# A change to a kernel

A Trainium2 kernel in raw Bass. Each change is traced through the code before it is run; then its result is given, and at the end why.

## The inputs

From the reference program:

~~~python
kernel_name = 'mk_seq_postln_d1_jaxref_r8_a51fd0'
~~~

The reference program's inputs, by name, type and shape:

~~~text
L0_attn_x: float32 [4, 1024, 128]
L0_attn_w_aq: float32 [128, 8, 128]
L0_attn_w_ak: float32 [128, 8, 128]
L0_attn_w_av: float32 [128, 8, 128]
L0_attn_w_ao: float32 [8, 128, 128]
L0_ffn_w1_w: float32 [512, 128]
L0_ffn_w1_s: float32 [512]
L0_ffn_w2_w: float32 [512, 128]
L0_ffn_w2_s: float32 [512]
L0_ffn_h1_w: float32 [512, 512]
L0_ffn_h1_s: float32 [512]
L0_ffn_h2_w: float32 [512, 512]
L0_ffn_h2_s: float32 [512]
L0_ffn_w3_w: float32 [128, 512]
L0_ffn_w3_s: float32 [128]
~~~

## The kernel

This version passes the check below. Parts that the changes do not touch are left out, as marked.

~~~python
from contextlib import ExitStack
import concourse.bass as bass
import numpy as np
from concourse import mybir
F32 = mybir.dt.float32
F32R = mybir.dt.float32r
BF16 = mybir.dt.bfloat16
I32 = mybir.dt.int32
ACT = mybir.ActivationFunctionType
ALU = mybir.AluOpType
AX = mybir.AxisListType
B, T, M = 4, 1024, 128
H, D = 8, 128
HID = 512
P = 128
BANK = 512
HEADS = B * H
PAIRS_OF = H // 2
PAIRS = HEADS // 2
NI = T // P
CHUNKS = T // BANK
TOKENS = B * T
BLOCKS = TOKENS // P
HT = HID // P
EPS = 1e-5
FFN_AT = (0, HID, 2 * HID, (2 + HT) * HID, (2 + 2 * HT) * HID)
FFN_COLS = FFN_AT[4] + HT * M
SCORE_SCALE = 1.0 / D
MASKED = -1e30
QH, QL, KH, KL = range(4)
ROPE_TILES = [(0, 0), (1, 0), (0, 1), (1, 1)]
QK_STEP = ((0, 0, 2, 2),) * 2
PRODUCT_STEP = ((0, 1, 2, 2),) * 2
SUM_STEP = ((2, 2, 4, 5), (2, 2, 4, 6))
HIGH_STEP = ((3, 3, 5, 6), (3, 3, 6, 8))
LOW_STEP = ((3, 4, 6, 7), (3, 4, 7, 8))
V_STEP = (4, 5, 6, 7)
PV0_PIECES = ({6: range(0, 2), 7: range(2, 4)}, {5: range(0, 2), 6: range(2, 4)})
PV1_PIECES = {1: range(0, 2), 2: range(2, 4), 3: range(4, 8)}
ADD0_STEP, ADD1_STEP = 0, 4
X_STEPS = (5, 7)
X_HIGH_STEPS, X_LOW_STEPS = (3, 5), (0, 1)
FILLS_OF = [1 if i < 4 else 2 for i in range(NI)]
FIRST_FILL = [sum(FILLS_OF[:i]) for i in range(NI)]
NT = sum(FILLS_OF)
MASK_COLS = BANK
def score_layout(ib):
    width = (ib + 1) * P
    return width, width if ib < 4 else max(2 * P, width - BANK)
NQK, NV = len(QK_STEP[0]), len(V_STEP)
PV_BANK = 7
FILL_BANKS = ((4, 6, 3, 5, 5, 6, 5, 6, 1, 5, 3, 4), (5, 5, 3, 4, 6, 4, 5, 6, 4, 1, 6, 3))
QK_BANKS = ((1, 5, 4, 6), (6, 4, 6, 5))
V_BANKS = (4, 4, 6, 1)
def plan_banks():
    uses = {}
    for off in range(2):
        for s in range(NI):
            ib, tile_off = (s + 2) % NI, off + (s + 2) // NI
            first = 2 * (ib % 2)
            uses["s", tile_off, ib] = [first, first + 1] if ib >= 4 else [first]
            for nth in range(FIRST_FILL[s], FIRST_FILL[s] + FILLS_OF[s]):
                uses["t", off, nth] = [FILL_BANKS[off][nth]]
            for j in range(NQK):
                if QK_STEP[off][j] == s:
                    uses["qk", off + 1, j] = [QK_BANKS[off][j]]
            for c in range(NV):
                if V_STEP[c] == NI * off + s:
                    uses["v", 0, c] = [V_BANKS[c]]
    return uses
USES = plan_banks()
ORDER = list(USES)
def build(nc, xT, x_tok, w_q, w_k, w_vT, w_o, rope, ident_in, mask_in, f1, f2, g1, g2, f3, scales, out):
    qk_split = nc.dram_tensor("qk_split", (H, P, 4, P), F32, kind="Internal").ap()
    v_split = nc.dram_tensor("v_split", (H // 2, P, 2, 2 * P), F32, kind="Internal").ap()
    ctx = ExitStack()
    with ctx:
        def sem(name):
            return ctx.enter_context(nc.semaphore(name))
        rT = ctx.enter_context(nc.sbuf_tensor("rT", [P, TOKENS], F32))
        ident = ctx.enter_context(nc.sbuf_tensor("ident", [P, P], F32))
        ffn_raw = ctx.enter_context(nc.sbuf_tensor("ffn_raw", [P, FFN_COLS], F32))
# ... lines 83 to 85 left out
def run(nc, outer, sem, rT, ident, qk_split, v_split, xT, w_q, w_k, w_vT, w_o, rope_in, ident_in, mask_in,
        ffn_raw, ffn_weights, ffn_loaded, x_tok, scales_in, out):
    ctx = outer.enter_context(ExitStack())
    def sb(name, shape, dt=F32, where=ctx):
        return where.enter_context(nc.sbuf_tensor(name, shape, dt))
# ... lines 91 to 110 left out
    pT = [sb("pT0", [P, 2, 4, BANK], F32R), pT1]
    probs = sb("probs", [P, 4, T])
    neg_max = sb("neg_max", [P, 2 * NI])
    row_sum = sb("row_sum", [P, 2 * NI])
    inv_sum = sb("inv_sum", [P, 2 * NI])
    ctx.close()
    ffn.place_tensors()
    psum = outer.enter_context(nc.psum_tensor("psum", [P, 8 * BANK], F32))
# ... lines 119 to 121 left out
    VO_BANKS = (3, PV_BANK)
    assert not taken & set(VO_BANKS)
    def vo_ps(half):
        return psum[:, VO_BANKS[half] * BANK:(VO_BANKS[half] + 1) * BANK]
    weight_parts = ((slice(0, 2), w_stage), (slice(2, H), qk_parts))
    qk_loaded = [sem("qk_loaded0"), sem("qk_loaded1")]
    vo_loaded, masks_loaded, rope_loaded = sem("vo_loaded"), sem("masks_loaded"), [sem("rope_loaded0"), sem("rope_loaded1")]
    x_loaded = [sem(f"x_loaded{b}") for b in range(B)]
    qk_high, qk_low, x_high, x_low = sem("qk_w_high"), sem("qk_w_low"), sem("x_high"), sem("x_low")
    vo_ready, vo_high, vo_low = sem("vo_ready"), sem("vo_high"), sem("vo_low")
    w_saved, warm_zero = sem("w_saved"), sem("warm_zero")
    mask_zero = sem("mask_zero")
    W_SAVED = 16 * (H + PAIRS_OF)
    mask_written = (sem("mask_written"), NI)
    scores_opened = sem("scores_opened")
    scores_ready = (sem("scores_ready"), NI)
    max_ready = (sem("max_ready"), NI)
    exp_done = (sem("exp_done"), NI)
    inv_ready = (sem("inv_ready"), NI)
    probs_ready = (sem("probs_ready"), NI)
    t_filled = (sem("t_filled"), NT)
    t_high = (sem("t_high"), NT)
    t_low = (sem("t_low"), NT)
    qk_projected = (sem("qk_projected"), NQK)
    cos_done = (sem("cos_done"), 4)
    sin_done = (sem("sin_done"), 4)
    rope_done = (sem("rope_done"), 4)
    rope_high = (sem("rope_high"), 4)
    rope_low = (sem("rope_low"), 4)
    v_projected = (sem("v_projected"), NV)
    v_high = (sem("v_high"), NV)
    v_low = (sem("v_low"), NV)
    pv_done = (sem("pv_done"), CHUNKS)
    pv_added = (sem("pv_added"), CHUNKS)
    swap_done = [(sem(f"swap_done{j}"), 32) for j in range(NQK)]
    w_staged = [(sem("w_staged0"), 16), (sem("w_staged1"), 16)]
    wv_staged = sem("wv_staged")
    pool_passed = sem("pool_passed")
    ffn.use_psum(psum, (pv_added[0], HEADS * CHUNKS))
    def score_row(ib):
        width, near = score_layout(ib)
        first = BANK - near if ib >= 4 else 0
        return score_ps[:, ib % 2, first:first + width]
    def masked_piece(ib):
        return score_row(ib)[:, :score_layout(ib)[1]]
    def prob_block(ib, jb):
        width, near = score_layout(ib)
        at = (jb * P + near) % width
        return probs[:, ib % 4, at:at + P]
    def number(head):
        return 2 * head[0] + head[1]
    def step_on(head, by):
        return head[0], head[1] + by
    def parity(head):
        return head[1] % 2
    def exists(head):
        n = number(head)
        return not isinstance(n, int) or 0 <= n < HEADS
    def wait_for(eng, signal, head, nth):
        semaphore, each = signal
        if exists(head):
            eng.wait_ge(semaphore, each * number(head) + nth + 1)
    def wait_for_pair(eng, signal, pair, nth):
        if not isinstance(pair, int) or pair >= 0:
            eng.wait_ge(signal[0], signal[1] * pair + nth + 1)
    def wait_for_swap(eng, head, tile):
        if exists(head):
            eng.wait_ge(swap_done[tile][0], 32 * number(head) + 32)
    def earlier(head, nth, by, each):
        return step_on(head, (nth - by) // each), (nth - by) % each
    def run_pairs(eng, body):
        for s in range(NI):
            body((-1, 1), s, 0)
        for b in range(B):
            steps(b, 0, body)
            with eng.Fori(1, PAIRS_OF - (b == B - 1)) as hp:
                steps(b, hp, body)
        steps(B - 1, PAIRS_OF - 1, body)
        for s in range(NI):
            body((PAIRS, 0), s, B)
    def steps(b, hp, body):
        for off in range(2):
            for s in range(NI):
                body((PAIRS_OF * b + hp, off), s, b)
    def rope_tasks(head, s, steps):
        found = []
        for j in range(NQK):
            for later in range(2):
                if steps[(head[1] - later) % 2][j] == s + NI * later and exists(step_on(head, 1 - later)):
                    found.append((step_on(head, 1 - later), j))
        return found
    def v_tasks(head, s):
        return [c for c in range(NV) if V_STEP[c] == NI * head[1] + s and exists(head)]
    def is_last(head):
        return isinstance(head[0], int) and number(head) == HEADS - 1
    def wait_for_stages(eng):
        last = (PAIRS - 1, 1)
        wait_for(eng, cos_done, last, NQK - 1)
        wait_for(eng, rope_low, last, NQK - 1)
        wait_for_pair(eng, v_projected, PAIRS - 1, NV - 1)
    def is_first(head):
        return isinstance(head[0], int) and number(head) == 0
    def before_first(head):
        return isinstance(head[0], int) and head[0] < 0
    def odd_of_batch(head, b):
        return isinstance(head[0], int) and number(head) == H * b + 1 and b < B - 1
    def pair_exists(pair):
        return not isinstance(pair, int) or 0 <= pair < PAIRS
    def bank(*use):
        return psum[:, USES[use][0] * BANK:(USES[use][0] + 1) * BANK]
    def wait_for_banks(pe, pair, *use):
        for b in USES[use]:
            at, back = ORDER.index(use), pair
            while True:
                at -= 1
                if at < 0:
                    at, back = len(ORDER) - 1, back - 1
                if isinstance(back, int) and back < -1:
                    break
                kind, off, nth = ORDER[at]
                if (b in USES[ORDER[at]] and kind == "qk" and nth < CHUNKS and isinstance(back, int)
                        and number((back, off)) == HEADS):
                    ffn.wait_for_first_r(pe, nth)
                    break
                if b not in USES[ORDER[at]] or not (pair_exists(back) if kind == "v" else exists((back, off))):
                    continue
                if kind == "v":
                    wait_for_pair(pe, v_low, back, nth)
                else:
                    signal = {"t": t_low, "qk": cos_done, "s": exp_done}[kind]
                    wait_for(pe, signal, (back, off), nth)
                break
    def split_products(out_ap, left, right, first, last, onto_mask=False):
        terms = ((0, 0), (0, 1), (1, 0))
        for i, (a, b) in enumerate(terms):
            ins = nc.tensor.matmul(out_ap, left[a], right[b], start=first and i == 0, stop=last and i == 2,
                                   skip_group_check=onto_mask)
        return ins
    with nc.Block() as block:
        @block.sync
        def _(sp):
# ... lines 263 to 268 left out
            def swap_halves(head):
                for j in range(NQK):
                    wait_for(sp, sin_done, head, j)
                    for lo, hi in ((0, 64), (64, 0)):
                        sp.dma_start(swapped[lo:lo + 64, j], by_sin[hi:hi + 64, j]).then_inc(swap_done[j][0], 16)
            def stage_pair(b, hp):
                pair = PAIRS_OF * b + hp
                dynamic = not isinstance(hp, int)
                for q in range(2):
                    head = (pair, q)
# ... lines 279 to 282 left out
                    if q == 0:
                        wait_for_pair(sp, v_projected, pair - 1, NV - 1)
                        sp.dma_start(wv_stage[:].bitcast(F32),
                                     v_split[bass.ds(sp.snap(hp + 0), 1)].rearrange("o p k d -> p (o k) d") if dynamic
                                     else v_split[hp]).then_inc(wv_staged, 16)
                    swap_halves(head)
            def values_of(pair):
                return v_parts[:, :, 2 * pair * P:2 * (pair + 1) * P].bitcast(F32)
            def weights_of(n):
                return (w_stage[:, n] if n < 2 else qk_parts[:, n - 2]).bitcast(F32)
            def first_batch_pair(pair):
                if pair == 1:
                    sp.wait_ge(w_saved, 3 * 16)
                for q in range(2):
                    head, n = (pair, q), 2 * pair + q
                    if pair > 0:
# ... lines 299 to 301 left out
                        if q == 0:
                            wait_for_pair(sp, v_projected, pair - 1, NV - 1)
                            sp.dma_start(wv_stage[:].bitcast(F32), values_of(pair)).then_inc(wv_staged, 16)
                    swap_halves(head)
# ... lines 306 to 325 left out
            ffn.load_tokens(sp)
            ffn.sync_program(sp)
        @block.tensor
        def _(pe):
            def scores(head, ib):
                wait_for(pe, rope_low, head, 1 if ib < 4 else 3)
                pair, off = head if ("s", head[1], ib) in USES else (head[0] - 1, head[1] + 2)
                wait_for_banks(pe, pair, "s", off, ib)
                q, k = ([qk[:, parity(head), which, part] for part in range(2)] for which in range(2))
                left = [a[:, ib * P:(ib + 1) * P] for a in q]
                width, near = score_layout(ib)
                if width > near:
                    split_products(score_row(ib)[:, near:], left, [a[:, :width - near] for a in k], True, True)
                wait_for(pe, mask_written, head, ib)
                last = split_products(masked_piece(ib), left, [a[:, width - near:width] for a in k], False, True,
                                      onto_mask=True)
                last.then_inc(scores_ready[0], 1)
            def transpose_probs(head, ib):
                wait_for(pe, probs_ready, head, ib)
                for f in range(FILLS_OF[ib]):
                    nth = FIRST_FILL[ib] + f
                    wait_for_banks(pe, head[0], "t", head[1], nth)
                    for jb in range(4 * f, min(4 * f + 4, ib + 1)):
                        last = nc.tensor.transpose(bank("t", head[1], nth)[:, (jb % 4) * P:(jb % 4 + 1) * P],
                                                   prob_block(ib, jb), ident[:])
                    last.then_inc(t_filled[0], 1)
            def project_qk(running, nth):
                head = step_on(running, 1)
                if nth == 0:
                    pe.wait_ge(w_staged[parity(head)][0], 16 * (head[0] + head[1] // 2) + 16)
                    pe.wait_ge(x_low, CHUNKS * (number(head) // H) + CHUNKS)
                wait_for_banks(pe, running[0], "qk", head[1], nth)
                w = w_stage[:, parity(head)]
                which, c = ROPE_TILES[nth]
                batch_parity = number(head) // H % 2
                if isinstance(batch_parity, int):
                    x = x_moving[:, batch_parity].rearrange("p a t -> p (a t)")
                    x = [x[:, part * T + c * BANK:part * T + (c + 1) * BANK] for part in range(2)]
                else:
                    x = x_moving[:].rearrange("p b a t -> p (b a t)")
# ... lines 366 to 368 left out
            def project_v(pair, b, nth):
                if nth == 0:
                    pe.wait_ge(wv_staged, 16 * pair + 16)
                wait_for_banks(pe, pair, "v", 0, nth)
                for i in range(2):
                    t0 = (2 * nth + i) * P
                    last = split_products(bank("v", 0, nth)[:, i * 2 * P:(i + 1) * 2 * P],
                                          [x_moving[:, b % 2, part, t0:t0 + P] for part in range(2)],
                                          (wv_stage[:, 0], wv_stage[:, 1]), True, True)
                last.then_inc(v_projected[0], 1)
            def attend(head, chunk, key_blocks):
                if key_blocks[0] == 0:
                    wait_for(pe, t_low, head, NT - 2 if chunk else 3)
                    pair = head[0] + head[1] // 2
                    wait_for_pair(pe, v_low, pair, NV - 1 if chunk else 1)
                    wait_for(pe, pv_added, *earlier(head, chunk, 1, CHUNKS))
                if 4 in key_blocks:
                    wait_for(pe, t_low, head, NT - 1)
                for jb in key_blocks:
                    i0 = max(0, jb * P - chunk * BANK)
                    last = split_products(pv_ps[:, i0:], [vals[:, part, jb, parity(head)] for part in range(2)],
                                          [pT[chunk][:, part, jb, i0:] for part in range(2)],
                                          jb == 0, jb == 4 * chunk + 3)
                if key_blocks[-1] == 4 * chunk + 3:
                    last.then_inc(pv_done[0], 1)
            def step(head, s, b):
# ... lines 395 to 406 left out
                if is_first(head) and s == 1:
                    pe.wait_ge(vo_low, 2)
                if exists(ahead):
                    scores(ahead, (s + 2) % NI)
                if s == 6 and head[1] and exists(head):
                    attend(head, 0, PV0_PIECES[1][s])
                if exists(head):
                    transpose_probs(head, s)
                for target, j in rope_tasks(head, s, QK_STEP):
                    project_qk(step_on(target, -1), j)
                if is_last(head) and s == 0:
                    for c in range(CHUNKS):
                        wait_for_banks(pe, head[0], "qk", 2, c)
                        ffn.turn_first_r(pe, c, bank("qk", 2, c))
                for c in v_tasks(head, s):
                    project_v(head[0], b, c)
                if s in PV0_PIECES[head[1]] and exists(head) and not (s == 6 and head[1]):
                    attend(head, 0, PV0_PIECES[head[1]][s])
                if s in PV1_PIECES and exists(step_on(head, -1)):
                    attend(step_on(head, -1), 1, PV1_PIECES[s])
                if is_last(step_on(head, -1)) and s == 2:
# ... lines 428 to 433 left out
        def _(act):
# ... lines 435 to 443 left out
            def high_of_x(b, c):
                part = slice(c * BANK, (c + 1) * BANK)
                act.wait_ge(x_loaded[b], 16)
                if b >= 2 and c == 0:
                    act.wait_ge(v_projected[0], NV * PAIRS_OF * (b - 1))
                nc.scalar.activation(x_moving[:, b % 2, 0, part], raw_x[b][:, part], ACT.Copy).then_inc(x_high, 1)
            def high_of_weights(nth):
                act.wait_ge(qk_loaded[nth], 32)
                heads, parts = weight_parts[nth]
                raw_q, raw_k = (raw_w[:, i].rearrange("p (h d) -> p h d", h=H)[:, heads] for i in range(2))
                nc.scalar.activation(parts[:, :, QH], raw_q, ACT.Copy, scale=SCORE_SCALE).then_inc(qk_high, 1)
                nc.scalar.activation(parts[:, :, KH], raw_k, ACT.Copy).then_inc(qk_high, 1)
# ... lines 456 to 458 left out
            def exponentiate(head, ib):
                n = parity(head) * NI + ib
                wait_for(act, max_ready, head, ib)
                old_head, old = earlier(head, ib, 4, NI)
                wait_for(act, t_filled, old_head, FIRST_FILL[old] + FILLS_OF[old] - 1)
                width = (ib + 1) * P
                nc.scalar.activation(probs[:, ib % 4, :width], score_row(ib), ACT.Exp,
                                     bias=neg_max[:, n:n + 1], accum_out=row_sum[:, n:n + 1]).then_inc(exp_done[0], 1)
            def write_mask(head, ib):
                wait_for(act, exp_done, *earlier(head, ib, 2, NI))
                near = score_layout(ib)[1]
                nc.scalar.activation(masked_piece(ib), mask[:, MASK_COLS - near:], ACT.Copy).then_inc(mask_written[0], 1)
            def transposed_high(head, ib):
                chunk = ib // 4
                if ib % 4 == 0:
                    wait_for(act, pv_done, step_on(head, -1), chunk)
                for f in range(FILLS_OF[ib]):
                    nth = FIRST_FILL[ib] + f
                    n_blocks = min(4, ib + 1 - 4 * f)
                    wait_for(act, t_filled, head, nth)
                    nc.scalar.activation(
                        pT[chunk][:, 0, 4 * f:4 * f + n_blocks, (ib % 4) * P:(ib % 4 + 1) * P],
                        bank("t", head[1], nth)[:, :n_blocks * P].rearrange("p (j i) -> p j i", i=P),
                        ACT.Copy).then_inc(t_high[0], 1)
            def roped_high(head, j):
                which, c = ROPE_TILES[j]
                wait_for(act, rope_done, head, j)
                if j == 0:
                    wait_for(act, scores_ready, step_on(head, -2), NI - 1)
                nc.scalar.activation(qk[:, parity(head), which, 0, c * BANK:(c + 1) * BANK], swapped[:, j],
                                     ACT.Copy).then_inc(rope_high[0], 1)
            def values_high(pair, nth):
                wait_for_pair(act, v_projected, pair, nth)
                if nth == 0:
                    wait_for(act, pv_done, (pair, -1), 1)
                nc.scalar.activation(vals[:, 0, 2 * nth:2 * nth + 2].rearrange("p j q m -> p (j q m)"),
                                     bank("v", 0, nth), ACT.Copy).then_inc(v_high[0], 1)
            def step(head, s, b):
# ... lines 497 to 500 left out
                if before_first(head) and s == 2:
                    high_of_weights(1)
                if before_first(head) and s == 4:
                    act.wait_ge(scores_opened, 2)
                    act.wait_ge(vo_ready, 1)
                    for half in range(2):
                        nc.scalar.activation(v_parts[:, 0, half * BANK:(half + 1) * BANK], vo_ps(half),
                                             ACT.Copy).then_inc(vo_high, 1)
                if odd_of_batch(head, b) and b == 0 and s in X_STEPS:
                    high_of_x(b + 1, X_STEPS.index(s))
                if odd_of_batch(step_on(head, 1), b) and b > 0 and s in X_HIGH_STEPS:
                    high_of_x(b + 1, X_HIGH_STEPS.index(s))
                if is_first(head) and s == 4:
                    act.wait_ge(qk_low, 2)
                if exists(ahead):
                    exponentiate(ahead, (s + 1) % NI)
                if exists(step_on(head, (s + 3) // NI)):
                    write_mask(step_on(head, (s + 3) // NI), (s + 3) % NI)
                for target, j in rope_tasks(head, s, HIGH_STEP):
                    roped_high(target, j)
                if exists(head):
                    transposed_high(head, s)
                if is_last(head) and s == NI - 1:
                    ffn.load_silu(act)
                for c in v_tasks(head, s):
                    values_high(head[0], c)
                if is_last(head) and s >= 1:
                    if s == 1:
                        wait_for_stages(act)
                    ffn.weights_high(act, s - 1)
            run_pairs(act, step)
            ffn.scalar_program(act)
        @block.vector
        def _(dve):
            def low_of_x(b, c):
                part = slice(c * BANK, (c + 1) * BANK)
                dve.wait_ge(x_high, CHUNKS * b + c + 1)
                nc.vector.tensor_tensor(x_moving[:, b % 2, 1, part], raw_x[b][:, part],
                                        x_moving[:, b % 2, 0, part].bitcast(F32), ALU.subtract).then_inc(x_low, 1)
            def raw_of(which, heads):
                return raw_w[:, which].rearrange("p (h d) -> p h d", h=H)[:, heads]
            def first_low_of_weights():
                heads, parts = weight_parts[0]
                dve.wait_ge(qk_high, 1)
                nc.vector.scalar_tensor_tensor(parts[:, :, QL], raw_of(0, heads), SCORE_SCALE,
                                               parts[:, :, QH].bitcast(F32), ALU.mult, ALU.subtract)
                dve.wait_ge(qk_high, 2)
                nc.vector.tensor_tensor(parts[:, :, KL], raw_of(1, heads), parts[:, :, KH].bitcast(F32),
                                        ALU.subtract).then_inc(qk_low, 1)
                dve.wait_ge(qk_low, 1)
                for buffer in range(2):
                    dve.sem_inc(w_staged[buffer][0], 16)
            def low_of_queries():
                heads, parts = weight_parts[1]
                dve.wait_ge(qk_high, 3)
                nc.vector.scalar_tensor_tensor(parts[:, :, QL], raw_of(0, heads), SCORE_SCALE,
                                               parts[:, :, QH].bitcast(F32), ALU.mult, ALU.subtract)
            def low_of_keys():
                heads, parts = weight_parts[1]
                dve.wait_ge(qk_high, 4)
                nc.vector.tensor_tensor(parts[:, :, KL], raw_of(1, heads), parts[:, :, KH].bitcast(F32),
                                        ALU.subtract).then_inc(qk_low, 1)
            def low_of_values(half):
                part = slice(half * BANK, (half + 1) * BANK)
                dve.wait_ge(vo_high, half + 1)
                nc.vector.tensor_tensor(v_parts[:, 1, part], vo_ps(half), v_parts[:, 0, part].bitcast(F32),
                                        ALU.subtract).then_inc(vo_low, 1)
# ... lines 568 to 570 left out
            def negative_max(head, ib):
                n = parity(head) * NI + ib
                wait_for(dve, scores_ready, head, ib)
                nc.vector.tensor_reduce(neg_max[:, n:n + 1], score_row(ib), AX.X, ALU.max,
                                        negate=True).then_inc(max_ready[0], 1)
            def inverse_sum(head, ib):
                n = parity(head) * NI + ib
                wait_for(dve, exp_done, head, ib)
                nc.vector.reciprocal(inv_sum[:, n:n + 1], row_sum[:, n:n + 1]).then_inc(inv_ready[0], 1)
            def transposed_low(head, ib):
                chunk = ib // 4
                for f in range(FILLS_OF[ib]):
                    nth = FIRST_FILL[ib] + f
                    n_blocks = min(4, ib + 1 - 4 * f)
                    high, low = (pT[chunk][:, part, 4 * f:4 * f + n_blocks, (ib % 4) * P:(ib % 4 + 1) * P]
                                 for part in range(2))
                    wait_for(dve, t_high, head, nth)
                    nc.vector.tensor_tensor(
                        low, bank("t", head[1], nth)[:, :n_blocks * P].rearrange("p (j i) -> p j i", i=P),
                        high.bitcast(F32), ALU.subtract).then_inc(t_low[0], 1)
            def rope_products(head, j):
                c = ROPE_TILES[j][1]
                projected = bank("qk", 1 if parity(head) else 2, j)
                if is_first(head):
                    dve.wait_ge(rope_loaded[c], 16)
                wait_for(dve, qk_projected, head, j)
                wait_for_swap(dve, step_on(head, -1), j)
                wait_for(dve, rope_low, step_on(head, -1), j)
                nc.vector.tensor_tensor(by_sin[:, j], projected, rope[:, 1, c * BANK:(c + 1) * BANK],
                                        ALU.mult).then_inc(sin_done[0], 1)
                nc.vector.tensor_tensor(by_cos[:, j], projected, rope[:, 0, c * BANK:(c + 1) * BANK],
                                        ALU.mult).then_inc(cos_done[0], 1)
            def second_sum():
                wait_for_swap(dve, (0, 0), 1)
                wait_for(dve, cos_done, (0, 0), 1)
                wait_for(dve, rope_done, (0, 0), 0)
                nc.vector.tensor_tensor(swapped[:, 1], by_cos[:, 1], swapped[:, 1], ALU.add).then_inc(rope_done[0], 1)
            def first_low(j):
                which, c = ROPE_TILES[j]
                high, low = (qk[:, 0, which, part, c * BANK:(c + 1) * BANK] for part in range(2))
                wait_for(dve, rope_high, (0, 0), j)
                nc.vector.tensor_tensor(low, swapped[:, j], high.bitcast(F32), ALU.subtract).then_inc(rope_low[0], 1)
            def values_low(pair, nth):
                high, low = (vals[:, part, 2 * nth:2 * nth + 2].rearrange("p j q m -> p (j q m)") for part in range(2))
                wait_for_pair(dve, v_high, pair, nth)
                nc.vector.tensor_tensor(low, bank("v", 0, nth), high.bitcast(F32),
                                        ALU.subtract).then_inc(v_low[0], 1)
            def add_head(head, chunk):
                if not exists(head):
                    return
                col = number(head) // H * T + chunk * BANK
                acc = rT[:, bass.ds(col, BANK)] if not isinstance(col, int) else rT[:, col:col + BANK]
                wait_for(dve, pv_done, head, chunk)
                wait_for(dve, pv_added, *earlier(head, chunk, 2, CHUNKS))
                if isinstance(head[0], int) and number(head) % H == 0:
                    if number(head) == H and chunk == 0:
                        dve.wait_ge(w_saved, W_SAVED)
                    nc.vector.tensor_copy(acc, pv_ps[:]).then_inc(pv_added[0], 1)
                else:
                    nc.vector.tensor_tensor(acc, pv_ps[:], acc, ALU.add).then_inc(pv_added[0], 1)
            def step(head, s, b):
                if before_first(head) and s == 3:
                    for j in range(2):
                        first_low(j)
                if odd_of_batch(head, b) and b == 0 and s in X_STEPS:
                    low_of_x(b + 1, X_STEPS.index(s))
                max_first = s == 5 and head[1] == 1
                if max_first and exists(head):
                    negative_max(head, 7)
                if exists(step_on(head, (s + 1) // NI)):
                    inverse_sum(step_on(head, (s + 1) // NI), (s + 1) % NI)
                if s == ADD1_STEP:
                    add_head(step_on(head, -1), 1)
                if exists(step_on(head, (s + 2) // NI)) and not max_first:
                    negative_max(step_on(head, (s + 2) // NI), (s + 2) % NI)
                if s == ADD0_STEP and not is_last(step_on(head, -1)):
                    add_head(step_on(head, -1), 0)
                if exists(head):
                    transposed_low(head, s)
                if is_last(head):
                    if s == 1:
                        for c in range(CHUNKS):
                            ffn.add_first_r(dve, c, bank("qk", 2, c))
                    if s == 2:
                        ffn.norm_stats(dve, 0, 0)
                    if s == 3:
                        ffn.norm_means(dve, 0, 0)
                    if s == 4:
                        ffn.norm_root(dve, 0, 0, 0)
                        ffn.norm_root(dve, 0, 0, 1)
                    if s == 5:
                        ffn.norm_root(dve, 0, 0, 2)
                    if s == 6:
                        add_head(head, 0)
                if is_last(step_on(head, -1)) and s == 3:
                    ffn.first_low(dve)
                for target, j in rope_tasks(head, s, PRODUCT_STEP):
                    rope_products(target, j)
                if before_first(head) and s == 2:
                    second_sum()
                if before_first(head) and s == NI - 1:
                    for half in range(2):
                        low_of_values(half)
                    low_of_queries()
                if is_first(head) and s == 0:
                    low_of_keys()
                for c in v_tasks(head, s):
                    values_low(head[0], c)
            run_pairs(dve, step)
            ffn.vector_program(dve)
        @block.gpsimd
        def _(pool):
            nc.gpsimd.memset(mask[:, :MASK_COLS - P], 0.0).then_inc(mask_zero, 1)
            nc.gpsimd.memset(warm[:], 0.0).then_inc(warm_zero, 1)
            def normalize(head, ib):
                n = parity(head) * NI + ib
                wait_for(pool, inv_ready, head, ib)
                pool.sem_inc(pool_passed, 1)
                p = probs[:, ib % 4, :(ib + 1) * P]
                nc.gpsimd.tensor_scalar(p, p, inv_sum[:, n:n + 1], 1.0, ALU.mult, ALU.mult).then_inc(probs_ready[0], 1)
            def low_of_x(b, c):
                part = slice(c * BANK, (c + 1) * BANK)
                pool.wait_ge(x_high, CHUNKS * b + c + 1)
                nc.gpsimd.tensor_tensor(x_moving[:, b % 2, 1, part], raw_x[b][:, part],
                                        x_moving[:, b % 2, 0, part].bitcast(F32), ALU.subtract).then_inc(x_low, 1)
            def rope_sum(head, j):
                wait_for_swap(pool, head, j)
                wait_for(pool, cos_done, head, j)
                nc.gpsimd.tensor_tensor(swapped[:, j], by_cos[:, j], swapped[:, j], ALU.add).then_inc(rope_done[0], 1)
            def roped_low(head, j):
                which, c = ROPE_TILES[j]
                high, low = (qk[:, parity(head), which, part, c * BANK:(c + 1) * BANK] for part in range(2))
                wait_for(pool, rope_high, head, j)
                nc.gpsimd.tensor_tensor(low, swapped[:, j], high.bitcast(F32), ALU.subtract).then_inc(rope_low[0], 1)
            def step(head, s, b):
                ahead = step_on(head, (s + 1) // NI)
                if exists(ahead):
                    normalize(ahead, (s + 1) % NI)
                if odd_of_batch(head, b) and b > 0 and s in X_LOW_STEPS:
                    low_of_x(b + 1, X_LOW_STEPS.index(s))
                for target, j in rope_tasks(head, s, SUM_STEP):
                    if is_first(target) and j == 2:
                        wait_for(pool, rope_done, target, 1)
                    if not (is_first(target) and j == 1):
                        rope_sum(target, j)
                for target, j in rope_tasks(head, s, LOW_STEP):
                    if is_first(target) and j == 2:
                        wait_for(pool, rope_low, target, 1)
                    if not (is_first(target) and j < 2):
                        roped_low(target, j)
                if is_last(head) and 2 <= s <= 5:
# ... lines 722 to 726 left out
TWO = TOKENS // (2 * BANK)
PER = BANK // P
F1, F2, G1, G2, F3 = FFN_AT
S1, S2, SG1, SG2, S3 = 0, HT, 2 * HT, 3 * HT, 4 * HT
RSQRT_STEPS = 3
RSQRT_SEED = float(0x5F3759DF)
LINKS = 5 + 3 * RSQRT_STEPS
TERMS = ((0, 0), (0, 1), (1, 0))
PIECES = FFN_COLS // BANK
PIECES_OF = {base: end // BANK for base, end in ((F1, G1), (G1, G2), (G2, F3), (F3, FFN_COLS))}
def known(two):
    return not isinstance(two, int) or 0 <= two < TWO
def wait_two(eng, signal, two, nth):
    if known(two):
        eng.wait_ge(signal[0], signal[1] * two + nth + 1)
def run_all(body):
    def run(eng):
        body(0)
        with eng.Fori(1, TWO - 1) as two:
            body(two)
        body(TWO - 1)
        body(TWO)
    return run
def chunk_of(tensor, two, c):
    if isinstance(two, int):
        return tensor[:, (2 * two + c) * BANK:(2 * two + c + 1) * BANK]
    return tensor[:, bass.ds((2 * two + c) * BANK, BANK)]
class FeedForward:
# ... lines 755 to 780 left out
    def sb(self, name, shape, dt=F32):
        return self.ctx.enter_context(self.nc.sbuf_tensor(name, shape, dt))
# ... lines 783 to 795 left out
    def use_psum(self, psum, all_added):
        self.ps = psum[:].rearrange("p (c o n) -> p c o n", c=2, o=HT)
        self.all_added = all_added
    def gate_ps(self, o, c, which):
        return self.ps[:, c, 2 * ((o + 1) % 2) + which]
    def w_at(self, base, part, k, o):
        return self.w[:, part, base + k + o:base + k + o + P]
    def load_tokens(self, sp):
        sp.dma_start(self.y[:, :2 * PER], self.x_tok[:, :2 * PER]).then_inc(self.first_loaded, 16)
        sp.dma_start(self.scales[:], self.scales_in).then_inc(self.scales_loaded, 16)
        sp.dma_start(self.y[:, 2 * PER:], self.x_tok[:, 2 * PER:]).then_inc(self.rest_loaded, 16)
    def sync_program(self, sp):
        def body(two):
            if known(two - 1 if isinstance(two, int) else 0):
                for c in range(1 if isinstance(two, int) and two == TWO else 2):
                    wait_two(sp, self.out_ready, two - 1, c)
                    if isinstance(two, int):
                        at = (two - 1) * 2 * PER + c * PER
                        rows = slice(at, at + PER)
                    else:
                        rows = bass.ds((two - 1) * (2 * PER) + c * PER, PER)
                    sp.dma_start(self.out[:, rows], self.y[:, rows]).then_inc(self.stored, 16)
        run_all(body)(sp)
        sp.wait_ge(self.stored, 32 * TWO)
    def wait_for_first_r(self, pe, c):
        wait_two(pe, self.r_added, 0, c)
    def turn_first_r(self, pe, c, dst):
        src = self.rT[:, c * BANK:(c + 1) * BANK]
        for i in range(PER):
            last = self.nc.tensor.transpose(dst[:, i * P:(i + 1) * P], src[:, i * P:(i + 1) * P], self.ident[:])
        last.then_inc(self.r_turned[0], 1)
    def first_y_ps(self, c):
        return self.ps[:, 0, 2 * c]
    def turn_first_y(self, pe, c):
        wait_two(pe, self.y_ready, 0, c)
        for i in range(PER):
            last = self.nc.tensor.transpose(self.first_y_ps(c)[:, i * P:(i + 1) * P],
                                            self.block_of(0, c * PER + i), self.ident[:])
        last.then_inc(self.y_turned[0], 1)
    def tensor_program(self, pe):
        nc, ps, ident, hid, yT = self.nc, self.ps, self.ident, self.hid, self.yT
        def turn_r(two, c):
            wait_two(pe, self.r_staged, two, c)
            for i in range(PER):
                last = nc.tensor.transpose(ps[:, 0, c, i * P:(i + 1) * P], self.r_stage[:, c, i * P:(i + 1) * P],
                                           ident[:])
            last.then_inc(self.r_turned[0], 1)
        def turn_y(two, c):
            wait_two(pe, self.y_ready, two, c)
            for i in range(PER):
                last = nc.tensor.transpose(ps[:, 0, c, i * P:(i + 1) * P], self.y_norm[:, c, i], ident[:])
            last.then_inc(self.y_turned[0], 1)
# ... lines 848 to 904 left out
        def turn_out(two, c):
            wait_two(pe, self.out_copied, two, c)
            for i in range(PER):
                last = nc.tensor.transpose(ps[:, c, 1, i * P:(i + 1) * P], self.outT[:, c, i * P:(i + 1) * P], ident[:])
            last.then_inc(self.out_turned[0], 1)
        def ahead(two, turn, layer):
            if known(two + 1 if isinstance(two, int) else 0):
                for c in range(2):
                    wait_two(pe, self.gelu_done, two, 2 * layer * HT + c)
                    turn(two + 1, c)
# ... lines 915 to 928 left out
    def load_silu(self, act):
        self.nc.scalar.activation(self.silu_at[:], self.ident[:, :1], ACT.Silu)
    def weights_high(self, act, i):
        if i == 0:
            act.wait_ge(self.ffn_loaded, 80)
        piece = slice(i * BANK, (i + 1) * BANK)
        self.nc.scalar.activation(self.w[:, 0, piece], self.raw[:, piece], ACT.Copy).then_inc(self.w_high, 1)
    def scalar_program(self, act):
# ... lines 937 to 943 left out
        def body(two):
            def split_y():
                if known(two + 1 if isinstance(two, int) else 0):
                    for c in range(2):
                        wait_two(act, self.y_turned, two + 1, c)
                        nc.scalar.activation(self.yT[:, c, 0], ps[:, 0, c], ACT.Copy).then_inc(self.yT_high[0], 1)
            if not known(two):
                self.scale_and_store_rest(act)
                return
            def gated_high(nth):
                o, c = divmod(nth, 2)
                wait_two(act, self.value_done, two, nth)
                if nth < 2:
                    wait_two(act, self.out_filled, two - 1, c)
                nc.scalar.activation(hid[:, c, 0, 0, o], value[:, nth % 4], ACT.Copy).then_inc(self.hid_high[0], 1)
# ... lines 959 to 982 left out
    def scale_and_store_rest(self, act):
        t = self.norms[1]
        act.wait_ge(self.shift_ready, 1)
        for i in range(PER, 2 * PER):
            part = self.block_of(TWO - 1, i)
            last = self.nc.scalar.activation(part, part, ACT.Identity, bias=t["work"][:, i:i + 1],
                                             scale=t["rstd"][:, i:i + 1])
        last.then_inc(self.rest_scaled, 1)
        act.wait_ge(self.rest_scaled, 1)
        rows = slice((2 * TWO - 1) * PER, 2 * TWO * PER)
        act.dma_start(self.out[:, rows], self.y[:, rows]).then_inc(self.stored, 16)
    def weights_low(self, pool, i):
        pool.wait_ge(self.w_high, i + 1)
        piece = slice(i * BANK, (i + 1) * BANK)
        self.nc.gpsimd.tensor_tensor(self.w[:, 1, piece], self.raw[:, piece], self.w[:, 0, piece].bitcast(F32),
                                     ALU.subtract).then_inc(self.w_low, 1)
    def gpsimd_program(self, pool):
        nc = self.nc
        def keep_y(two):
            if known(two if isinstance(two, int) else 0):
                for c in range(2):
                    wait_two(pool, self.y_ready, two, c)
                    nc.gpsimd.tensor_copy(chunk_of(self.y_flat, two, c),
                                          self.y_norm[:, c].rearrange("p b m -> p (b m)")).then_inc(self.y_kept[0], 1)
# ... lines 1007 to 1009 left out
        def body(two):
            if known(two + 1 if isinstance(two, int) else 0):
                for c in range(2):
                    wait_two(pool, self.r_turned, two, c)
                    nc.gpsimd.tensor_copy(self.r_stage[:, c], chunk_of(self.rT, two + 1, c)).then_inc(
                        self.r_staged[0], 1)
            keep_y(two + 1)
        run_all(body)(pool)
    def block_of(self, two, i):
        if isinstance(two, int):
            return self.y[:, two * 2 * PER + i]
        return self.y[:, bass.ds(two * (2 * PER) + i, 1)].rearrange("p o m -> p (o m)")
    def norm_link(self, dve, which, two, nth, ins):
        ins.then_inc(self.links[which][0], 1)
        wait_two(dve, self.links[which], two, nth)
    def norm_stats(self, dve, which, two, first=0):
        t = self.norms[which]
        for i in range(first, 2 * PER):
            last = self.nc.vector.bn_stats(t["stats"][:, i], self.block_of(two, i))
        self.norm_link(dve, which, two, 0, last)
        dve.sem_inc(self.norm_passed, 1)
# ... lines 1031 to 1043 left out
    def norm_root(self, dve, which, two, nth):
        t = self.norms[which]
        var, work, rstd = t["var"][:], t["work"][:], t["rstd"][:]
        at = 5 + 3 * nth
        self.norm_link(dve, which, two, at, self.nc.vector.scalar_tensor_tensor(
            work, rstd, -0.5, rstd, ALU.mult, ALU.mult))
        self.norm_link(dve, which, two, at + 1, self.nc.vector.tensor_tensor(work, work, var, ALU.mult))
        self.norm_link(dve, which, two, at + 2, self.nc.vector.scalar_tensor_tensor(
            rstd, work, 1.5, rstd, ALU.add, ALU.mult))
    def first_half_means(self, dve, two):
        t = self.norms[1]
        wait_two(dve, self.y_summed, two, 0)
        for i in range(PER):
            last = self.nc.vector.bn_stats(t["stats"][:, i], self.block_of(two, i))
        last.then_inc(self.first_stats, 1)
        dve.wait_ge(self.first_stats, 1)
        for i in range(PER):
            last = self.nc.vector.bn_aggr(t["mean_var"][:, i], t["stats"][:, i])
        last.then_inc(self.first_means, 1)
    def norm_factors(self, dve, which, two, first=0):
        self.norm_stats(dve, which, two, first)
        self.norm_means(dve, which, two, first)
        for nth in range(RSQRT_STEPS):
            self.norm_root(dve, which, two, nth)
    def add_first_r(self, dve, c, src):
        if c == 0:
            dve.wait_ge(self.first_loaded, 16)
        wait_two(dve, self.r_turned, 0, c)
        part = chunk_of(self.y_flat, 0, c)
        self.nc.vector.tensor_tensor(part, src, part, ALU.add).then_inc(self.r_added[0], 1)
        if c == 1:
            wait_two(dve, self.r_added, 0, 1)
    def normalize(self, dve, two, c):
        t = self.norms[0]
        wait_two(dve, self.y_turned, two - 1, c)
        wait_two(dve, self.y_kept, two - 1, c)
        for i in range(c * PER, (c + 1) * PER):
            last = self.nc.vector.tensor_scalar(self.y_norm[:, c, i - c * PER], self.block_of(two, i),
                                                t["mean_var"][:, i, :1], t["rstd"][:, i:i + 1], ALU.subtract,
                                                ALU.mult)
        last.then_inc(self.y_ready[0], 1)
    def normalize_first(self, pool):
        t = self.norms[0]
        wait_two(pool, self.links[0], 0, LINKS - 1)
        for c in range(2):
            for i in range(c * PER, (c + 1) * PER):
                part = self.block_of(0, i)
                last = self.nc.gpsimd.tensor_scalar(part, part, t["mean_var"][:, i, :1], t["rstd"][:, i:i + 1],
                                                    ALU.subtract, ALU.mult)
            last.then_inc(self.y_ready[0], 1)
        wait_two(pool, self.y_ready, 0, 1)
        pool.sem_inc(self.y_kept[0], 2)
    def first_low(self, dve):
        for c in range(2):
            wait_two(dve, self.yT_high, 0, c)
            self.nc.vector.tensor_tensor(self.yT[:, c, 1], self.first_y_ps(c), self.yT[:, c, 0].bitcast(F32),
                                         ALU.subtract).then_inc(self.yT_low[0], 1)
    def vector_program(self, dve):
# ... lines 1102 to 1104 left out
        def first_norm(two):
            if not known(two if isinstance(two, int) else 0):
                return
            for c in range(2):
                wait_two(dve, self.r_turned, two, c)
                part = chunk_of(self.y_flat, two, c)
                nc.vector.tensor_tensor(part, ps[:, 0, c], part, ALU.add).then_inc(self.r_added[0], 1)
            wait_two(dve, self.r_added, two, 1)
            self.norm_factors(dve, 0, two)
            for c in range(2):
                self.normalize(dve, two, c)
        def split_y(two):
            if known(two if isinstance(two, int) else 0):
                for c in range(2):
                    wait_two(dve, self.yT_high, two, c)
                    nc.vector.tensor_tensor(self.yT[:, c, 1], ps[:, 0, c], self.yT[:, c, 0].bitcast(F32),
                                            ALU.subtract).then_inc(self.yT_low[0], 1)
        def second_norm(two):
# ... lines 1123 to 1128 left out
            if at_end:
                nc.vector.scalar_tensor_tensor(t["work"][:], t["mean_var"][:, :, 0], -1.0, t["rstd"][:], ALU.mult,
                                               ALU.mult).then_inc(self.shift_ready, 1)
            for i in range(PER if at_end else 2 * PER):
                part = self.block_of(two, i)
# ... lines 1134 to 1137 left out
        def low(two, c, layer_parity, o, nth):
            wait_two(dve, self.hid_high, two, nth)
            nc.vector.tensor_tensor(hid[:, c, layer_parity, 1, o], value[:, nth % 4],
                                    hid[:, c, layer_parity, 0, o].bitcast(F32),
                                    ALU.subtract).then_inc(self.hid_low[0], 1)
        def body(two):
# ... lines 1144 to 1146 left out
            for nth in range(2 * HT):
# ... lines 1148 to 1150 left out
                nc.vector.scalar_tensor_tensor(value[:, nth % 4], self.gate_ps(o, c, 1),
                                               scales[:, S2 + o:S2 + o + 1], self.gate[:, nth % 2], ALU.mult,
                                               ALU.mult).then_inc(self.value_done[0], 1)
                if nth >= 1:
                    low(two, (nth - 1) % 2, 0, (nth - 1) // 2, nth - 1)
# ... lines 1156 to 1177 left out
def kernel(**inputs):
    import concourse.bacc as bacc
    from concourse.bass_utils import run_bass_kernel_spmd
    def take(name):
        return np.asarray(inputs["L0_" + name])
    def c(a):
        return np.ascontiguousarray(a)
# ... lines 1185 to 1189 left out
    def by_tile(a, tiles):
        return a.T.reshape(tiles, P, -1).transpose(1, 0, 2).reshape(P, -1)
# ... lines 1192 to 1212 left out
    args = [nc.dram_tensor(n, a.shape, mybir.dt.from_np(a.dtype), kind="ExternalInput").ap() for n, a in arrays.items()]
    out = nc.dram_tensor("out", (P, BLOCKS, M), F32, kind="ExternalOutput").ap()
# ... lines 1215 to 1218 left out
~~~

## The check

Each version is built for the chip and then run in the instruction-level simulator with its race detector on. The run must end, and the outputs must be finite and agree with the reference within bounds. A version can fail by a data race, a semaphore race, a deadlock, NaN or inf, wrong values, a read of memory that it has not written, or a refusal by the build. The simulator fills memory that was never written with NaN and refuses most reads of bytes that still belong to an earlier tile.

## Change 1, to the kernel above

~~~diff
--- before.py
+++ after.py
@@ -51,7 +51,9 @@
 PV_BANK = 7
 FILL_BANKS = ((4, 6, 3, 5, 5, 6, 5, 6, 1, 5, 3, 4), (5, 5, 3, 4, 6, 4, 5, 6, 4, 1, 6, 3))
 QK_BANKS = ((1, 5, 4, 6), (6, 4, 6, 5))
-V_BANKS = (4, 4, 6, 1)
+V_BANKS = (3, 4, 6, 1)
+V_HIGH_STEP = (5, 6, 6, 7)
+V_AHEAD = (1,)
 def plan_banks():
     uses = {}
     for off in range(2):
@@ -210,8 +212,8 @@
                 if steps[(head[1] - later) % 2][j] == s + NI * later and exists(step_on(head, 1 - later)):
                     found.append((step_on(head, 1 - later), j))
         return found
-    def v_tasks(head, s):
-        return [c for c in range(NV) if V_STEP[c] == NI * head[1] + s and exists(head)]
+    def v_tasks(head, s, steps=V_STEP):
+        return [c for c in range(NV) if steps[c] == NI * head[1] + s and exists(head)]
     def is_last(head):
         return isinstance(head[0], int) and number(head) == HEADS - 1
     def wait_for_stages(eng):
@@ -516,14 +518,18 @@
                     exponentiate(ahead, (s + 1) % NI)
                 if exists(step_on(head, (s + 3) // NI)):
                     write_mask(step_on(head, (s + 3) // NI), (s + 3) % NI)
+                for c in v_tasks(head, s, V_HIGH_STEP):
+                    if c in V_AHEAD:
+                        values_high(head[0], c)
                 for target, j in rope_tasks(head, s, HIGH_STEP):
                     roped_high(target, j)
                 if exists(head):
                     transposed_high(head, s)
                 if is_last(head) and s == NI - 1:
                     ffn.load_silu(act)
-                for c in v_tasks(head, s):
-                    values_high(head[0], c)
+                for c in v_tasks(head, s, V_HIGH_STEP):
+                    if c not in V_AHEAD:
+                        values_high(head[0], c)
                 if is_last(head) and s >= 1:
                     if s == 1:
                         wait_for_stages(act)
@@ -645,6 +651,9 @@
                     negative_max(step_on(head, (s + 2) // NI), (s + 2) % NI)
                 if s == ADD0_STEP and not is_last(step_on(head, -1)):
                     add_head(step_on(head, -1), 0)
+                for c in v_tasks(head, s, V_HIGH_STEP):
+                    if c in V_AHEAD:
+                        values_low(head[0], c)
                 if exists(head):
                     transposed_low(head, s)
                 if is_last(head):
@@ -674,8 +683,9 @@
                     low_of_queries()
                 if is_first(head) and s == 0:
                     low_of_keys()
-                for c in v_tasks(head, s):
-                    values_low(head[0], c)
+                for c in v_tasks(head, s, V_HIGH_STEP):
+                    if c not in V_AHEAD:
+                        values_low(head[0], c)
             run_pairs(dve, step)
             ffn.vector_program(dve)
         @block.gpsimd
~~~

### Trace

1. Hunks in the diff's order.
 - Constants: `V_BANKS` goes from (4, 4, 6, 1) to (3, 4, 6, 1), so tile 0 of the projected values moves from PSUM bank 4 to bank 3. New names are `V_HIGH_STEP = (5, 6, 6, 7)` and `V_AHEAD = (1,)`. `V_STEP` stays (4, 5, 6, 7).
 - `v_tasks` gets a `steps` argument, default `V_STEP`.
 - Scalar step: `values_high` now follows `V_HIGH_STEP`. Tile 1 comes before `roped_high` and `transposed_high`, the others after. Touches `vals` part 0, `v_projected`, `v_high`.
 - Vector step, first piece: tile 1 `values_low` sits before `transposed_low`.
 - Vector step, second piece: the other `values_low` calls sit at the end of the step. Touches `vals` part 1, `v_high`, `v_low`.
 - The tensor engine still calls `v_tasks(head, s)`, so its steps are 4, 5, 6, 7.

2. Names and operands. `V_HIGH_STEP` and `V_AHEAD` are module constants defined before use. `v_tasks(head, s, V_HIGH_STEP)` on an even head gives [] at s=4, [0] at s=5, [1, 2] at s=6 and [3] at s=7. On an odd head, NI*1+s is at least 8, so nothing matches. Each tile is read once per pair, in order 0, 1, 2, 3, so the counts of `v_high` and `v_low` stay four per pair and in tile order. The instructions have the same form as before: ScalarE and VectorE read PSUM and write SBUF, with one PSUM input each. Legal.

3. Who uses bank 3? From `plan_banks`, scores for ib >= 4 take `[first, first + 1]` with `first = 2 * (ib % 2)`, so ib 5 and ib 7 take banks 2 and 3. With FILLS_OF = 1,1,1,1,2,2,2,2 the first fills are 0,1,2,3,4,6,8,10. For off 0, fills 2 (s=2) and 10 (s=7) are in bank 3. The QK banks never include 3. The part of ORDER around the change, off 0:
 - s=3: ("s",0,5) banks 2,3; ("t",0,3) bank 5.
 - s=4: ("s",0,6) banks 0,1; ("t",0,4) bank 5; ("t",0,5) bank 6; ("v",0,0) bank 3.
 - s=5: ("s",0,7) banks 2,3; ("t",0,6) bank 5; ("t",0,7) bank 6; ("v",0,1) bank 4.
 QK_STEP[0] is (0,0,2,2), so no qk entry falls at s=3, 4 or 5.

4. Does the write of v tile 0 into bank 3 at s=4 wait for the right reader? `wait_for_banks(pe, pair, "v", 0, 0)` walks back from ("v",0,0): the two fills and ("s",0,6) do not use bank 3, ("t",0,3) does not, ("s",0,5) does. It waits on `exp_done` of (pair, 0), ib 5. For pair 0 that is `exp_done` >= 6. The scalar engine runs `exponentiate(ahead, (s + 1) % NI)` for ib 5 at its step 4, ahead of any value task. The vector engine did `negative_max` for ib 5 at its step 3. Nothing there depends on tile 0. The write is ordered and reachable.

5. What does the next user of bank 3 wait for? That is scores ib 7, at tensor step 5: `scores(ahead, (s + 2) % NI)` with s=5 gives ib 7. The definition of `ahead` on this engine is in the lines left out (395 to 406). The plan's `tile_off = off + (s + 2) // NI` makes it the same head at s=5. In `wait_for_banks`, b=3 walks back one entry and finds ("v",0,0). The branch taken is `wait_for_pair(pe, v_low, back, nth)`, which for pair 0 is `wait_ge(v_low, 4*0 + 0 + 1)`, so `v_low` >= 1. For pair 2 it would be >= 9.

6. Who raises `v_low` to 1? Only `values_low(0, 0)`. No value task runs in the prologue head (-1, 1), because `exists` is false there. The first call is on the vector engine at step 5 of head (0, 0), in the last loop of `step`, since 0 is not in V_AHEAD. What stands before it in that step? With head[1] == 0, `max_first = s == 5 and head[1] == 1` is False. So these run in program order:
 - `inverse_sum(head, 6)`.
 - `negative_max(head, 7)`, with `wait_for(dve, scores_ready, head, 7)`, that is `scores_ready` >= 8.
 - `transposed_low(head, 5)`, waiting `t_high` >= 7 and 8.
 - Then `values_low(0, 0)`.
 VectorE is strict FIFO and its waits are in one instruction stream, so `values_low` cannot pass the wait for `scores_ready` >= 8.

7. Can `scores_ready` reach 8 without that? Increments come in ib order: ib 0 and 1 in the prologue at s=6 and 7, ib 2 to 6 at s=0 to 4 of head 0, which makes seven. The eighth is `last.then_inc(scores_ready[0], 1)` in scores ib 7, and its matmuls stand behind the wait `v_low` >= 1. So PE waits for `v_low` >= 1, and the vector engine waits for `scores_ready` >= 8 before it can increment `v_low`. The cycle is closed on printed lines.

8. Is there a second path around it? The scalar engine's `values_high(0, 0)` is also at its step 5, after `transposed_high(head, 5)`. That call waits for `t_filled` nth 6, or >= 7. Fill 6 is issued by `transpose_probs(head, 5)`, after scores ib 7 in the tensor program. So `v_high` >= 1 is blocked as well, a second independent cycle. The omitted scalar lines 497 to 500 cannot pull a later instruction forward. Could the vector engine's odd-head case help? `max_first` only applies to head[1] == 1, where there are no value tasks.

9. In the base the same tile was read at step 4: its `values_low` ended the vector engine's step 4, before `negative_max` of ib 7. It also lay in bank 4, which scores never use. The diff both delays the readers to step 5 and moves the tile into a score bank, and the combination makes the cycle.

10. Remaining places. Tile 1 in bank 4: PE writes it at s=5, and the next bank 4 use in off 0 is fill 11 at s=7. The readers at step 6 precede `transposed_high(head, 7)`, so this shows no cycle. Tile 2 in bank 6 and tile 3 in bank 1 keep their steps. The assertion `not taken & set(VO_BANKS)` names bank 3, but `taken` is in lines left out. Bank 3 already has fills and scores in the plan, so `taken` is not the union of all uses, and nothing printed makes it fire. The prologue use of bank 3 by `vo_ps(0)` ends before `vo_low` >= 2, which PE waits for at s=1 of the first head.

11. Weighing. The bank 3 cycle is met in the first pair at step 5, on every schedule, before any output is produced. No earlier unordered access or illegal operand shows in the printed lines. The small rest of doubt is the hidden assertion. The forecast is a deadlock: the tensor engine at scores ib 7 of head 0 waits for `v_low`, while the vector engine waits at `negative_max` of ib 7.

Verdict before the run: it deadlocks (chance of passing: 2 in 100).

### Result

The version deadlocked.

~~~text
DeadlockException: Deadlock detected!
simulate(): machine quiescent with 32 timeline(s) still parked — deadlock:
  core 0 I-12058: parked on SemWait { wait: SyncWait { sync_type: semaphore, id: 159, ant_name: Some("inv_ready"), wait_mode: sem_ge_imm, wait_value: Some(8), wait_reg: None }, receive_overhead_ns: 8 }
  core 0 I-6244: parked on SemWait { wait: SyncWait { sync_type: semaphore, id: 161, ant_name: Some("t_filled"), wait_mode: sem_ge_imm, wait_value: Some(7), wait_reg: None }, receive_overhead_ns: 8 }
  core 0 I-766: parked on SemWait { wait: SyncWait { sync_type: semaphore, id: 172, ant_name: Some("v_low"), wait_mode: sem_ge_imm, wait_value: Some(1), wait_reg: None }, receive_overhead_ns: 29 }
[cut]
~~~

## Trying a fix

Steps 5 to 8 found it. The tensor engine is parked on `v_low` >= 1 before scores ib 7, the scalar engine on `t_filled` >= 7 ahead of `values_high(0, 0)`, and `inv_ready` >= 8 lies downstream. Tile 0 must be read at step 4, which keeps bank 3.

~~~diff
--- before.py
+++ after.py
@@ -53,5 +53,5 @@
 QK_BANKS = ((1, 5, 4, 6), (6, 4, 6, 5))
 V_BANKS = (3, 4, 6, 1)
-V_HIGH_STEP = (5, 6, 6, 7)
+V_HIGH_STEP = (4, 6, 6, 7)
 V_AHEAD = (1,)
 def plan_banks():
~~~

With tile 0 read at step 4, `values_low` needs only scores up to ib 6 and fills 4 and 5, all issued before scores ib 7, so `v_low` reaches 1. Tile 1 stays ahead at step 6, where the tensor engine's `attend` wants `v_low` >= 2 only after the scores and transposes of that step. Bank 3's earlier reader is covered by `exp_done` >= 6. The left-out lines carry the remaining risk, a small one. Chance of passing: 90 in 100.

The patched version passed the check.

The run confirms that bank 3 holds tile 0 safely once its readers stand at step 4; nothing ran on a chip. The patch cures the fault and gives up the delay of tile 0's readers to step 5.

"Tile 0 must be read at step 4" is too strong: at step 5, `values_high` before `transposed_high` and `values_low` before `negative_max(head, 7)` would also do by the code. "needs only scores" omits `add_head`'s `pv_done` for later heads.

## Why change 1 failed

The deciding rule comes from the code: each engine runs its stream in order, so a reader that releases a bank must not stand behind a wait that the bank's next writer, or work queued after that writer, has to satisfy. Before the change tile 0 lay in bank 4, which no scores use, and both its readers ended step 4. The Trainium skill's "Debugging Trainium Hangs" counts unsatisfiable semaphore waits as a cause of kernel hangs, so a chip would hang too (not run).

The trace in hindsight. The forecast of a deadlock was right. Steps 5 to 7 decided it, and step 8's second cycle is the one whose scalar wait the message prints. Step 10 left open the assertion on `taken`, whose lines are left out; the simulator ran, so the assertion did not fire. Step 5 took the head of ib 7 from the plan because `ahead` on the tensor engine is left out, and the parked value 1 bears that out. Step 9 says that the move and the delay together make the cycle. The patched version ran with the move and without tile 0's delay and passed, which bears out one half; the delay with tile 0 still in bank 4 was not run.

To carry over. When a tile moves to another PSUM bank or its readers move to a later step, find the bank's next writer and check that every releasing reader comes, in its own engine's order, before any wait that this writer or work queued behind it must satisfy.
